# A change to a kernel

A Trainium2 kernel in raw Bass. Each change is traced through the code before it is run; then its result is given, and at the end why.

## The inputs

From the reference program:

~~~python
kernel_name = 'mk_prb_d1_jaxref_r4_3f738c'
~~~

The reference program's inputs, by name, type and shape:

~~~text
L0_attn_hidden_states: float32 [2, 1024, 1024]
L0_attn_q_weight: float32 [1024, 1024]
L0_attn_q_scale: float32 [1024]
L0_attn_k_weight: float32 [256, 1024]
L0_attn_k_scale: float32 [256]
L0_attn_v_weight: float32 [256, 1024]
L0_attn_v_scale: float32 [256]
L0_attn_o_weight: float32 [1024, 1024]
L0_attn_o_scale: float32 [1024]
L0_ffn_gate_w: int32 [1024, 3584]
L0_ffn_gate_z: int32 [8, 3584]
L0_ffn_gate_s: float32 [8, 3584]
L0_ffn_up_w: int32 [1024, 3584]
L0_ffn_up_z: int32 [8, 3584]
L0_ffn_up_s: float32 [8, 3584]
L0_ffn_down_w: int32 [3584, 1024]
L0_ffn_down_z: int32 [28, 1024]
L0_ffn_down_s: float32 [28, 1024]
~~~

## The kernel

This version passes the check below. Parts that the changes do not touch are left out, as marked.

~~~python
import concourse.bass as bass
from concourse import mybir
from contextlib import ExitStack
P = 128
T, H = 2048, 1024
S = 1024
KT = H // P
I = 3584
IT = I // P
PAIRS = IT // 2
D = 32
FQ, FK = 8, 2
NC = T // 512
NX = T // P
EPS = 1e-5
FMAX = 3.4028234663852886e38
XS = 256.0
QB = 4096.0
MU = 16384.0
UNITS, STEPS = 32, 512
LEAD = 25
EARLY = 14
TILES = 3 * IT
HALVES = 2
RING = 4
FLOOR = 2.0 ** -60
RMAX = bass.bass_isa.ReduceOp.max
def round_of(u, kt):
    return 8 * u + kt
def duo_of(u, j, hp):
    return 8 * u + 2 * j + hp
def early_rows(c, p):
    n = 12 * c + p - 34
    return range(n, n + 1) if 0 <= n < EARLY else range(0)
GU_VISITS = 8 * IT
DN_VISITS = 2 * 2 * IT
HALF_VISITS = GU_VISITS + DN_VISITS
TURNS = (1, 2)
def gu_visit(hf, t, g):
    return HALF_VISITS * hf + 16 * (t // 2) + 2 * g + t % 2
def dn_visit(hf, oh, it, s):
    return HALF_VISITS * hf + GU_VISITS + 2 * IT * oh + 2 * it + s
DN_BLOCKS = 2 * (IT // 4)
HALF_BLOCKS = IT + DN_BLOCKS
def gu_block(hf, t):
    return HALF_BLOCKS * hf + t
def dn_block(hf, oh, q):
    return HALF_BLOCKS * hf + IT + (IT // 4) * oh + q
def block_visit(k):
    hf, j = k // HALF_BLOCKS, k % HALF_BLOCKS
    if j < IT:
        return gu_visit(hf, j, KT - 1)
    oh, q = (j - IT) // (IT // 4), (j - IT) % (IT // 4)
    return dn_visit(hf, oh, 4 * q + 3, 1)
class Tally:
    def __init__(self, sem):
        self.sem, self.base, self.n = sem, 0, 0
    def inc(self, ins):
        self.n += 1
        return ins.then_inc(self.sem, 1)
    def value(self):
        return self.base + self.n
    def enter(self, start, i, per):
        self.base, self.n = start + i * per, 0
    def leave(self, total):
        self.base, self.n = 0, total
def layer_kernel(nc, x, wq, sq, wk, sk, wv, sv, wo, so, gw, gz, gs, uw, uz, us, dw, dz, ds, out, zscr, wscr, yscr, kscr, vscr, rscr):
    f32, f16, i32 = mybir.dt.float32, mybir.dt.float16, mybir.dt.int32
    ALU = mybir.AluOpType
    ACT = mybir.ActivationFunctionType
    AX = mybir.AxisListType.X
    add, sub, mult, amin, amax, iseq = ALU.add, ALU.subtract, ALU.mult, ALU.min, ALU.max, ALU.is_equal
    ctx = ExitStack()
    with ctx:
        def sb(name, shape, dt=f32):
            return ctx.enter_context(nc.sbuf_tensor(name, shape, dt))
        def sem(name):
            return ctx.enter_context(nc.semaphore(name))
        xT = sb("xT", [P, 2, 2, KT, S], f16)
        zone = sb("zone", [P, 139 * 256])
        zone_a = zone[:, 0:64 * 256]
        zone_b = zone[:, 64 * 256:139 * 256]
        def view(zone, kb, words, dt=f32):
            v = zone[:, kb * 256:kb * 256 + words]
            return v if dt == f32 else v.bitcast(dt)
        x_all = view(zone_a, 0, 16384).rearrange("p (b n c) -> p b n c", b=2, n=16)
        def x_tile(i):
            c, j = i // 4, i % 4
            return x_all[:, c // 2, 4 * j:4 * j + 4, 256 * (c % 2):256 * (c % 2) + 256]
        def quarters(v):
            return v.rearrange("p (n c) -> p n c", n=4)
# ... lines 92 to 101 left out
        mask = view(zone_b, 68, 512)
        def output(p):
            return rv2[:, p, :] if p < 2 else outs[:, p % 3, :]
        qz = view(zone_a, 0, 16384, f16).rearrange("p (g h c) -> p g h c", g=16, h=2)
        vz = view(zone_b, 0, 4096).rearrange("p (g k d) -> p g k d", g=16, k=8)
        kz = view(zone_b, 16, 4096, f16).rearrange("p (n h c) -> p n h c", n=4, h=2)
        qst = view(zone_b, 0, 3072, f16).rearrange("p (n h c) -> p n h c", n=3, h=4)
        kst = view(zone_b, 16, 1024, f16).rearrange("p (n c) -> p n c", n=2)
        prob = view(zone_b, 24, 8192).rearrange("p (n c) -> p n c", n=8)
        num = view(zone_b, 56, 1024).rearrange("p (n c) -> p n c", n=2)
        den = view(zone_b, 60, 1024).rearrange("p (n c) -> p n c", n=2)
        vst = view(zone_b, 68, 512).rearrange("p (n k d) -> p n k d", n=2, k=8)
        duo = [view(zone_b, kb, 1024) for kb in (12, 20, 64)]
        zone_d = zone_b[:, 74 * 256:75 * 256]
        mxs = zone_d[:, 0:64].rearrange("p (n h c) -> p n h c", n=2, h=2)
        mtop = zone_d[:, 64:80]
        ones = zone_d[:, 80:112]
        dcp = zone_d[:, 112:144].rearrange("p (n c) -> p n c", n=2)
        woT = view(zone_b, 32, 4096, f16).rearrange("p (k c) -> p k c", k=KT)
        woraw = view(zone_b, 48, 2048).rearrange("p (n c) -> p n c", n=2)
        wosg = view(zone_b, 64, 1024, f16).rearrange("p (n c) -> p n c", n=2)
        yo2 = view(zone_b, 64, 1024).rearrange("p (n c) -> p n c", n=2)
        fino = view(zone_b, 68, 1024, i32).rearrange("p (n c) -> p n c", n=2)
        ro = view(zone_b, 0, 2048).rearrange("p (n c) -> p n c", n=4)
        snat_g = view(zone_b, 0, 1024)[0:IT, :].rearrange("t (g c) -> t g c", g=KT)
# ... lines 127 to 131 left out
        def x_half(hf):
            return xT[:, hf].rearrange("p h k t -> p (h k t)").bitcast(f32)
        def sums(hf, oh):
            return x_half(hf)[:, 4096 * oh:4096 * oh + 4096].rearrange("p (o c) -> p o c", o=4)
        def rows(hf, n):
            if hf == 0:
                return view(zone, 96 + 8 * (n % 2), 2048).rearrange("p (b c) -> p b c", b=4)
            return x_half(0)[:, 2048 * n:2048 * n + 2048].rearrange("p (b c) -> p b c", b=4)
# ... lines 140 to 147 left out
        sm = sb("sm", [P, 274])
        def cols(a, n):
            return sm[:, a:a + n]
        ssum, spar, cc = cols(0, 20), cols(20, 20), cols(40, 20)
# ... lines 152 to 154 left out
        cm, cmr, fac, gam = cols(140, 3), cols(143, 3), cols(146, 3), cols(149, 1)
# ... lines 156 to 162 left out
        ps = ctx.enter_context(nc.psum_tensor("ps", [P, 8, 512], f32))
        def bank16(b):
            return ps[:, b, :].bitcast(f16)
        def turn_bank(i):
            return 2 if i in (1, 3) else 6
        def output_bank(n):
            return n % 6 if n < 36 else 3 + n % 3
# ... lines 170 to 181 left out
        WSRC = [(wq, i * P) for i in range(FQ)] + [(wk, i * P) for i in range(FK)] + [(wv, i * P) for i in range(FK)]
        NW = len(WSRC)
        QKV = [10, 11] + list(range(10))
        block = ctx.enter_context(nc.Block())
        @block.sync
        def _(sp):
            def load_x(c):
                for i in range(4 * c, 4 * c + 4):
                    b, r0 = i // 8, (i % 8) * P
                    sp.dma_start(x_tile(i), quarters(x[b, r0:r0 + P, :])).then_inc(s[f"x_in{c}" if c else f"x_first{i}"], 16)
            def load_w(k):
                if k >= 8:
                    sp.wait_ge(s["sgn_done"], k - 7)
                    sp.wait_ge(s["abs_done"], k - 7)
                src, w0 = WSRC[QKV[k]]
                sp.dma_start(wraw[:, k % 8, :], src[w0:w0 + P, :]).then_inc(s[f"w_in{k % 8}"], 16)
# ... lines 198 to 216 left out
            def load_q(u):
                g, c0, buf = u // 2, 512 * (u % 2), u % 3
                for part, to in ((0, 0), (1, 32), (0, 64)):
                    for h in range(4):
                        sp.dma_start(qst[to:to + 32, buf, h, :], qz[32 * h:32 * h + 32, g, part, c0:c0 + 512]
                                     ).then_inc(s[f"q_in{buf}"], 16)
            def load_k(g):
                for part, to in ((0, 0), (0, 32), (1, 64)):
                    sp.dma_start(kst[to:to + 32, g % 2, :], kscr[g // 4, part, 32 * (g % 4):32 * (g % 4) + 32, :]
                                 ).then_inc(s[f"k_in{g % 2}"], 16)
            def load_v(g):
                sp.dma_start(vst[:, g % 2, :, :].rearrange("p k d -> p (k d)"), vscr[g, :, :]).then_inc(s[f"v_in{g % 2}"], 16)
            def load_m(u):
                sp.wait_ge(s["mrow_ok"], u + 1)
                for part in range(2):
                    sp.dma_start(qst[96 + part:97 + part, u % 3, :, :].rearrange("a h (q c) -> a (h q) c", q=4),
                                 mrow[:, u % 2, part, :]).then_inc(s[f"m_in{u % 3}"], 16)
            def store_kv(b):
                sp.dma_start(kscr[2 * b:2 * b + 2].rearrange("n h p c -> p n h c"), kz[:, 2 * b:2 * b + 2, :, :]
                             ).then_inc(s["kv_out"], 16)
                sp.dma_start(vscr[8 * b:8 * b + 8].rearrange("g p c -> p g c"),
                             vz[:, 8 * b:8 * b + 8, :, :].rearrange("p g k d -> p g (k d)")).then_inc(s["kv_out"], 16)
            def compact_sums(u):
                sp.wait_ge(s["evd_ok"], u + 1)
                for h in range(4):
                    sp.dma_start(dcp[32 * h:32 * h + 32, u % 2, :],
                                 den[32 * h:32 * h + 1, u % 2, :].rearrange("a (j i) -> a j i", i=16)
                                 ).then_inc(s[f"dc_in{u % 2}"], 16)
            def store_inverse(u):
                sp.wait_ge(s["rc_ok"], u + 1)
                sp.dma_start(rscr[u, :].rearrange("(p i) -> p i", i=16), dcp[:, u % 2, :]).then_inc(s["rs_out"], 16)
            def spread_inverse(u):
                sp.wait_ge(s["rs_out"], 16 * (u + 1))
                for h in range(4):
                    sp.dma_start(den[32 * h:32 * h + 32, u % 2, :], rscr[u, 512 * h:512 * h + 512].partition_broadcast(32)
                                 ).then_inc(s[f"rb_in{u % 2}"], 16)
            sp.wait_ge(s["lq_ok"], 20)
            sp.wait_ge(s["h2_ok"], 20)
            sp.wait_ge(s["v_out"], 4)
            store_kv(0)
            sp.wait_ge(s["kv_out"], 32)
            load_k(0)
            load_q(0)
            load_q(1)
            load_k(1)
            sp.wait_ge(s["lq_ok"], 40)
            sp.wait_ge(s["h2_ok"], 40)
            sp.wait_ge(s["v_out"], 8)
            store_kv(1)
            load_v(0)
            load_m(0)
            sp.wait_ge(s["kv_out"], 64)
            load_q(2)
            def preset_weights(n):
                t, m = n // 3, n % 3
                if n >= 4:
                    sp.wait_ge(s[f"weights{n % 4}"], 16 * (n // 4))
                sp.dma_start(wscr[t, m, :, :], zscr[t, m, :].partition_broadcast(P)).then_inc(s[f"preset{n % 4}"], 16)
            sp.wait_ge(s["z_out"], 16)
            for e in range(STEPS):
                u, k = e // 16, e % 16
                if e % 6 == 0 and e // 6 < TILES:
                    preset_weights(e // 6)
# ... lines 280 to 311 left out
            def load_block(k):
                hf, j, buf = k // HALF_BLOCKS, k % HALF_BLOCKS, k % RING
                if j < IT:
                    src = wscr[j, 0:2, :, :].rearrange("m p c -> p m c")
                    dst = ring[:, buf, :].rearrange("p (m c) -> p m c", m=2)
                else:
                    oh, q = (j - IT) // (IT // 4), (j - IT) % (IT // 4)
                    src = wscr[4 * q:4 * q + 4, 2, :, 512 * oh:512 * oh + 512].rearrange("t p c -> p t c")
                    dst = ring[:, buf, :].rearrange("p (t c) -> p t c", t=4)
                if k >= RING:
                    sp.wait_ge(s["second_pe"], block_visit(k - RING) + 1)
                sp.dma_start(dst, src).then_inc(s[f"wr_in{buf}"], 16)
            def store_y(ot, m0, b):
                for s2 in range(2):
                    sp.wait_ge(s["acc_ok"], m0 + s2 + 3)
                    sp.nop(nofuse=True)
                    sp.dma_start(yscr[bass.ds(ot, 1), :, b * S + s2 * 512:b * S + s2 * 512 + 512].rearrange("a p c -> p (a c)"),
                                 ro[:, 2 * b + s2, :]).then_inc(s[f"y_out{2 * b + s2}"], 16)
            def load_sums(hf, oh):
                src = yscr[4 * oh:4 * oh + 4, :, hf * S:(hf + 1) * S].rearrange("o p c -> p o c")
                sp.dma_start(sums(hf, oh), src).then_inc(s[f"y_in{2 * hf + oh}"], 16)
            def rows_of(of, hf, n):
                oh, th = n // 2, n % 2
                return of[hf, 512 * th:512 * th + 512, 512 * oh:512 * oh + 512].rearrange("(b p) c -> p b c", p=P)
            def load_rows(hf, n):
                sp.dma_start(rows(hf, n), rows_of(x, hf, n)).then_inc(s[f"xr_in{n % 2}"], 16)
            def store_rows(hf, n):
                sp.wait_ge(s["turn_ok"], 4 * (4 * hf + n) + 4)
                sp.dma_start(rows_of(out, hf, n), rows(hf, n)).then_inc(s["out_ok"], 16)
# ... lines 341 to 363 left out
            def turn_rows(j, n):
                sp.wait_ge(s["second_pe"], dn_visit(0, 1, IT - 1, 1) + 1)
                load_rows(0, n)
                load_rows(0, n + 1)
                load_block(gu_block(1, 2 * j + 2))
                load_block(gu_block(1, 2 * j + 3))
                store_rows(0, n)
                store_rows(0, n + 1)
                sp.wait_ge(s["out_ok"], 16 * (n + 2))
# ... lines 373 to 386 left out
        def _(pool):
            nc.gpsimd.memset(id32[:], 0.0).then_inc(s["ident"], 1)
            nc.gpsimd.memset(id16[:], 0.0).then_inc(s["ident"], 1)
            pool.wait_ge(s["ident"], 2)
            for m in (id32, id16):
                nc.gpsimd.affine_select(out=m[:], in_=m[:], compare_op=ALU.not_equal, fill=1.0, base=0,
                                        pattern=[[-1, P]], channel_multiplier=1).then_inc(s["ident"], 1)
            pool.wait_ge(s["cm_ok"], 1)
            nc.gpsimd.partition_all_reduce(cmr, cm, P, RMAX).then_inc(s["cmr_ok"], 1)
            pool.wait_ge(s["kv_out"], 32)
            nc.gpsimd.memset(kst[96:98, :, :], MU).then_inc(s["const_ok"], 1)
            pool.wait_ge(s["const_ok"], 1)
            nc.gpsimd.memset(ones, 1.0).then_inc(s["const_ok"], 1)
            def add_pair(u, j, hp):
                n, e = duo_of(u, j, hp), 16 * u + 4 * j + hp
                pool.wait_ge(s["exp_ok"], 2 * (e + 3))
                if n >= 3:
                    pool.wait_ge(s["dn_pe"], (n - 3) // 2 + 1)
                nc.gpsimd.tensor_tensor(duo[n % 3], prob[:, e % 8, :], prob[:, (e + 2) % 8, :], add).then_inc(s["sum_ok"], 1)
            def divide(u):
                pool.wait_ge(s[f"rb_in{u % 2}"], 64 * (u // 2 + 1))
                nc.gpsimd.tensor_tensor(num[:, u % 2, :], num[:, u % 2, :], den[:, u % 2, :], mult).then_inc(s["mu_ok"], 1)
            def tail_of(u):
                pool.wait_ge(s["oh_ok"], u + 1)
                c0 = 512 * (u % 2)
                nc.gpsimd.tensor_tensor(qz[:, u // 2, 1, c0:c0 + 512], num[:, u % 2, :], qz[:, u // 2, 0, c0:c0 + 512], sub
                                        ).then_inc(s["ol_ok"], 1)
            def add_weights(n):
                t, m = n // 3, n % 3
                pool.wait_ge(s[f"preset{n % 4}"], 16 * (n // 4 + 1))
                if m < 2:
                    src = (gw, uw)[m].rearrange("(g p) i -> p g i", p=P)[:, :, t * P:(t + 1) * P]
                    dst = wscr[t, m, :, :].rearrange("p (g c) -> p g c", g=KT)
                else:
                    src, dst = dw[t * P:(t + 1) * P, :], wscr[t, m, :, :]
                nc.gpsimd.dma_start(dst, src, accum_op=add, max_dma_last_dim=4096).then_inc(s[f"weights{n % 4}"], 16)
            for u in range(UNITS):
                for j in range(4):
# ... lines 425 to 433 left out
            for u in range(UNITS - 2, UNITS):
                divide(u)
                tail_of(u)
            pool.wait_ge(s["pmx_ok"], 1)
            nc.gpsimd.partition_all_reduce(pmr, pmx, P, RMAX).then_inc(s["pmr_ok"], 1)
            pool.wait_ge(s["pmx_ok"], 2)
            nc.gpsimd.partition_all_reduce(pmr2, pmx2, P, RMAX).then_inc(s["pmr_ok"], 1)
            for j in range(4):
                pool.wait_ge(s[f"y_out{j}"], 16 * FQ + 16)
            def split_hidden(hf, t):
                n = IT * hf + t
                pool.wait_ge(s["dve_ok"], gu_visit(hf, t, KT - 1) + 1)
                nc.gpsimd.tensor_copy(hT[:, t, 0, :], sil[:, t % 2, :]).then_inc(s["hi_ok"], 1)
                pool.wait_ge(s["hi_ok"], n + 1)
                nc.gpsimd.tensor_tensor(hT[:, t, 1, :], sil[:, t % 2, :], hT[:, t, 0, :], sub).then_inc(s["lo_ok"], 1)
            def add_attention(hf, oh, s2):
                pool.wait_ge(s["act_ok"], dn_visit(hf, oh, IT - 1, s2) + 1)
                pool.wait_ge(s[f"y_in{2 * hf + oh}"], 16)
                to = sums(hf, oh)[:, 2 * s2, :]
                nc.gpsimd.tensor_tensor(to, to, sil[:, s2, :], add).then_inc(s["add_ok"], 1)
            for hf in range(HALVES):
                for t in range(IT):
                    if hf == 1 and t == 24:
                        pool.wait_ge(s["out_ok"], 16 * 4)
                    split_hidden(hf, t)
                for oh in range(2):
# ... lines 460 to 462 left out
        def _(act):
            A = nc.scalar.activation
            def evac_high(i):
                act.wait_ge(s["xh_pe"], i + 1)
                A(xT[:, i // 8, 0, :, (i % 8) * P:(i % 8 + 1) * P], bank16(turn_bank(i)).rearrange("p (k c) -> p k c", k=KT),
                  ACT.Copy).then_inc(s["xh_out"], 1)
            def evac_low(i):
                act.wait_ge(s["xl_pe"], i + 1)
                A(xT[:, i // 8, 1, :, (i % 8) * P:(i % 8 + 1) * P], bank16(turn_bank(i) + 1).rearrange("p (k c) -> p k c", k=KT),
                  ACT.Copy).then_inc(s["xl_out"], 1)
            def signs(k):
                act.wait_ge(s[f"w_in{k % 8}"], 16 * (k // 8 + 1))
                if k >= 2:
                    act.wait_ge(s["wT_pe"], k - 1)
                A(wsg[:, k % 2, :], wraw[:, k % 8, :], ACT.Sign).then_inc(s["sgn_done"], 1)
            def evac_weights(k):
                f = QKV[k]
                act.wait_ge(s["wT_pe"], k + 1)
                A(wT[:, :, f * P:(f + 1) * P], bank16(4 + k % 2).rearrange("p (k c) -> p k c", k=KT),
                  ACT.Copy).then_inc(s["wT_out"], 1)
            def deviation(c):
                act.wait_ge(s["stat_ok"], c + 1)
                A(sd_, ve, ACT.Sqrt).then_inc(s["std_ok"], 1)
            def high(i):
                act.wait_ge(s["xc_ok"], i + 1)
                if i >= 2:
                    act.wait_ge(s["xh_pe"], i - 1)
                    act.wait_ge(s["l_ok"], i - 1)
                A(quarters(hst[:, i % 2, :]), x_tile(i), ACT.Copy, scale=fl[:, i:i + 1]).then_inc(s["h_ok"], 1)
            signs(0)
            signs(1)
# ... lines 494 to 512 left out
            def evac_output(c, p):
# ... lines 514 to 520 left out
                elif c:
                    act.wait_ge(s["lq_ok"], 10 * c)
                A(output(p), ps[:, output_bank(n), :], ACT.Copy, scale=cc[:, QKV[p]:QKV[p] + 1]).then_inc(s["y_ok"], 1)
                if n >= 1:
                    act.wait_ge(s["r_ok"], n)
                act.wait_ge(s["y_ok"], n + 1)
                A(mask, output(p), ACT.Abs, scale=0.0).then_inc(s["mask_ok"], 1)
            def head(c, p):
                f, b, s2 = QKV[p], c // 2, c % 2
                act.wait_ge(s["r_ok"], 12 * c + p + 1)
                if (c, f) == (0, 8):
                    act.wait_ge(s["z_out"], 16)
                z, f0, k = (qz, b * 8 + f, 0) if f < 8 else (kz, b * 2 + (f - 8), 1)
                A(z[:, f0, 0, s2 * 512:(s2 + 1) * 512], output(p), ACT.Copy, scale=fac[:, k:k + 1]).then_inc(s["h2_ok"], 1)
            def evac_turned_values(c):
                b, s2 = c // 2, c % 2
                if c == 0:
                    act.wait_ge(s["z_ok"], 1)
                for fv in range(2):
                    act.wait_ge(s["v_pe"], 2 * c + fv + 1)
                    src = ps[:, 6 + fv, :].rearrange("p (t g d) -> p g t d", t=4, g=4)
                    A(vz[:, b * 8 + fv * 4:b * 8 + fv * 4 + 4, 4 * s2:4 * s2 + 4, :], src, ACT.Copy,
                      scale=fac[:, 2:3]).then_inc(s["v_out"], 1)
            act.wait_ge(s["fac_ok"], 1)
            for c in range(NC):
                i = 4 * (c + 1)
                for p in range(12):
# ... lines 548 to 553 left out
                                signs(k + 1)
                            evac_weights(k)
                    if p == 4:
                        evac_turned_values(c)
                    if c + 1 < NC:
                        if p == 1:
                            deviation(c + 1)
                        elif p == 5:
                            high(i)
                            high(i + 1)
                        elif p == 6:
                            evac_high(i)
                        elif p == 7:
                            evac_low(i)
                            evac_high(i + 1)
                            high(i + 2)
                        elif p == 8:
                            evac_low(i + 1)
                            high(i + 3)
                        elif p == 9:
                            evac_high(i + 2)
                        elif p == 10:
                            evac_low(i + 2)
                            evac_high(i + 3)
                        elif p == 11:
                            evac_low(i + 3)
                head(c, 11)
            def exp_step(e):
                if e >= 8:
                    u, kt = (e - 8) // 16, (e - 8) % 16 // 2
                    act.wait_ge(s["pv_pe"], round_of(u, kt) + 1)
                    act.wait_ge(s["sum_ok"], duo_of(u, kt // 2, e % 2) + 1)
                for m in (2 * e, 2 * e + 1):
                    act.wait_ge(s["st_pe"], m + 1)
                    A(prob[:, e % 8, m % 2 * 512:(m % 2 + 1) * 512], ps[:, 3 + m % 3, :], ACT.Exp,
                      scale=gam[:, 0:1]).then_inc(s["exp_ok"], 1)
            def evacuate_values(u):
                act.wait_ge(s["pv_pe"], round_of(u, 7) + 1)
                if u >= 2:
                    act.wait_ge(s["ol_ok"], u - 1)
                A(num[:, u % 2, :], ps[:, 6, :], ACT.Copy).then_inc(s["ev_ok"], 1)
            def evacuate_sums(u):
                act.wait_ge(s["dn_pe"], 4 * u + 4)
                if u >= 2:
                    act.wait_ge(s["mu_ok"], u - 1)
                A(den[:, u % 2, :], ps[:, 7, :], ACT.Copy).then_inc(s["evd_ok"], 1)
            def head_of(u):
                act.wait_ge(s["mu_ok"], u + 1)
                c0 = 512 * (u % 2)
                A(qz[:, u // 2, 0, c0:c0 + 512], num[:, u % 2, :], ACT.Copy).then_inc(s["oh_ok"], 1)
            act.wait_ge(s["kv_out"], 64)
            exp_step(0)
            for e in range(STEPS):
                u, k = e // 16, e % 16
                if e + 1 < STEPS:
                    exp_step(e + 1)
                if k == 1 and u:
                    evacuate_values(u - 1)
                if k == 5 and u:
                    evacuate_sums(u - 1)
                if k == 10 and u >= 2:
                    head_of(u - 2)
            evacuate_values(UNITS - 1)
# ... lines 617 to 628 left out
            def act_oproj(ot, m0):
                for s2 in range(2):
                    act.wait_ge(s["o_pe"], m0 + s2 + 1)
                    act.wait_ge(s["acc_ok"], m0 + s2 + 1)
                    act.nop(nofuse=True)
                    A(yo2[:, s2, :], ps[:, s2, :], ACT.Copy,
                      scale=cc[:, bass.ds(ot + 12, 1)]).then_inc(s["yo_ok"], 1)
            for b in range(2):
                with act.Fori(0, FQ) as ot:
                    act_oproj(ot, ot * 2 + 16 * b)
            act.wait_ge(s["acc_ok"], 2 + 32)
            def act_gate(hf, t, g):
# ... lines 641 to 643 left out
                if g < KT - 1:
                    A(pair, pair, ACT.Copy, scale=tab[:, t, 0, g:g + 1]).then_inc(s["act_ok"], 1)
                else:
                    if IT * hf + t >= 2:
# ... lines 648 to 650 left out
                    A(sil[:, s2, :].rearrange("p (a c) -> p a c", a=2), pair, ACT.Silu,
                      scale=tab[:, t, 0, g:g + 1]).then_inc(s["act_ok"], 1)
            def act_down(hf, oh, it, s2):
                o = 4 * oh + 2 * s2
                pair = ps[:, 4 * s2:4 * s2 + 2, :]
                act.wait_ge(s["first_pe"], dn_visit(hf, oh, it, s2) + 1)
                if it < IT - 1:
                    A(pair, pair, ACT.Copy, scale=dtab[:, it, o:o + 1]).then_inc(s["act_ok"], 1)
                else:
                    act.wait_ge(s["lo_ok"], IT * (hf + 1))
                    if oh:
                        act.wait_ge(s["add_ok"], 4 * hf + s2 + 1)
                    A(sil[:, s2, :].rearrange("p (a c) -> p a c", a=2), pair, ACT.Copy,
                      scale=dtab[:, it, o:o + 1]).then_inc(s["act_ok"], 1)
            for hf in range(HALVES):
                for j in range(PAIRS):
# ... lines 667 to 674 left out
        def _(dve):
            V = nc.vector
            ch = Tally(s["chain"])
            def settle():
                dve.wait_ge(s["chain"], ch.value())
            def magnitude(k):
                f = QKV[k]
                dve.wait_ge(s[f"w_in{k % 8}"], 16 * (k // 8 + 1))
                V.tensor_reduce(ssum[:, f:f + 1], wraw[:, k % 8, :], AX, add,
                                apply_absolute_value=True).then_inc(s["abs_done"], 1)
            def moments(tiles):
                for i in tiles:
                    ch.inc(V.bn_stats(bn[:, i, 0:6], x_tile(i)[:, 0:2, :]))
                    ch.inc(V.bn_stats(bn[:, i, 6:12], x_tile(i)[:, 2:4, :]))
            def statistics(c):
                settle()
                for i in range(4 * c, 4 * c + 4):
                    ch.inc(V.bn_aggr(mv[:, i, :], bn[:, i, :]))
                settle()
                b4 = slice(4 * c, 4 * c + 4)
                V.tensor_scalar(ve, mv[:, b4, 1], EPS, None, add).then_inc(s["stat_ok"], 1)
                ch.inc(V.tensor_scalar(fl[:, b4], mv[:, b4, 1], 0.0, 0.0, mult, iseq))
                ch.inc(V.tensor_scalar(mark[:, b4], mv[:, b4, 0], 0.0, None, mult))
                settle()
                ch.inc(V.tensor_scalar(fl[:, b4], fl[:, b4], XS, None, mult))
# ... lines 700 to 713 left out
            def normalise(tiles):
                for i in tiles:
                    j = i % 4
                    V.tensor_scalar(x_tile(i), x_tile(i), mv[:, i, 0:1], rs[:, j:j + 1], sub, mult
                                    ).then_inc(s["norm_ok"], 1)
                for i in tiles:
                    dve.wait_ge(s["norm_ok"], i + 1)
                    V.tensor_scalar(x_tile(i), x_tile(i), 64.0, -64.0, amin, amax).then_inc(s["xc_ok"], 1)
            def low(i):
                dve.wait_ge(s["h_ok"], i + 1)
                if i >= 2:
                    dve.wait_ge(s["xl_pe"], i - 1)
                V.scalar_tensor_tensor(quarters(lst[:, i % 2, :]), x_tile(i), fl[:, i:i + 1], quarters(hst[:, i % 2, :]),
                                       mult, sub).then_inc(s["l_ok"], 1)
# ... lines 728 to 747 left out
            def channel_scales(a, b):
                ch.inc(V.tensor_scalar(cc[:, a:b], ssum[:, a:b], 1.0 / H, 1e-8, mult, amax))
                settle()
                ch.inc(V.tensor_tensor(cc[:, a:b], cc[:, a:b], spar[:, a:b], mult))
                settle()
                ch.inc(V.tensor_scalar(cc[:, a:b], cc[:, a:b], FMAX, -FMAX, amin, amax))
                settle()
# ... lines 755 to 773 left out
            def guard(y, r, f):
                ch.inc(V.tensor_scalar(r, y, 1e6, -1e6, amin, amax))
                ch.inc(V.tensor_scalar(f, y, 0.0, 0.0, mult, iseq))
                settle()
                dve.nop(nofuse=True)
                return V.copy_predicated(r, f, y)
            def guard_output(c, p):
                n = 12 * c + p
                dve.wait_ge(s["y_ok"], n + 1)
                if n:
                    dve.wait_ge(s["r_ok"], n)
                ch.inc(V.tensor_scalar(clamped, output(p), 1e6, -1e6, amin, amax))
                settle()
                dve.wait_ge(s["mask_ok"], n + 1)
                dve.nop(nofuse=True)
                V.copy_predicated(output(p), mask.bitcast(i32), clamped).then_inc(s["r_ok"], 1)
            def tail(c, p):
                f, b, s2 = QKV[p], c // 2, c % 2
                dve.wait_ge(s["h2_ok"], 10 * c + p - 1)
                z, f0, k = (qz, b * 8 + f, 0) if f < 8 else (kz, b * 2 + (f - 8), 1)
                V.scalar_tensor_tensor(z[:, f0, 1, s2 * 512:(s2 + 1) * 512], output(p), fac[:, k:k + 1],
                                       z[:, f0, 0, s2 * 512:(s2 + 1) * 512], mult, sub).then_inc(s["lq_ok"], 1)
            def row_max(i):
                u = i // 16
                if i % 16 == 0 and u >= 2:
                    dve.wait_ge(s["top_ok"], u - 1)
                for half in range(2):
                    dve.wait_ge(s["s_pe"], 2 * i + half + 1)
                    V.tensor_reduce(mxs[:, u % 2, half, i % 16:i % 16 + 1], ps[:, (2 * i + half) % 3, :], AX, amax).then_inc(s["max_ok"], 1)
            def top_max(u):
                dve.wait_ge(s["max_ok"], 32 * u + 32)
                V.tensor_reduce(mtop, mxs[:, u % 2, :, :].rearrange("p h c -> p c h"), AX, amax).then_inc(s["top_ok"], 1)
            def split_rows(u):
                dve.wait_ge(s["m_pe"], u + 1)
                m = ps[0:16, 7, 0:P]
                ch.inc(V.tensor_scalar(mrow[:, u % 2, 0, :], m, -1.0 / MU, None, mult))
                settle()
                V.scalar_tensor_tensor(mrow[:, u % 2, 1, :], m, -1.0 / MU, mrow[:, u % 2, 0, :], mult, sub).then_inc(s["mrow_ok"], 1)
            def invert(u):
                dve.wait_ge(s[f"dc_in{u % 2}"], 64 * (u // 2 + 1))
                V.reciprocal(dcp[:, u % 2, :], dcp[:, u % 2, :]).then_inc(s["rc_ok"], 1)
            for c in range(NC):
                i = 4 * (c + 1)
                for p in range(12):
# ... lines 818 to 821 left out
                        elif p == 1:
                            moments((i + 2, i + 3))
                            statistics(c + 1)
                        elif p == 2:
                            inverse_deviation(c + 1)
                            normalise((i, i + 1))
                        elif p == 3:
                            normalise((i + 2, i + 3))
                        elif 6 <= p < 10:
                            low(i + p - 6)
                    for r in early_rows(c, p - 1) if p else ():
                        row_max(r)
                    guard_output(c, p)
                    if p >= 3:
                        tail(c, p - 1)
                tail(c, 11)
                for r in early_rows(c, 11):
                    row_max(r)
            for i in range(EARLY, LEAD):
                row_max(i)
                if i == 15:
                    top_max(0)
                if i == 17:
                    split_rows(0)
            for e in range(STEPS):
                u, k = e // 16, e % 16
                if e + LEAD < STEPS:
                    row_max(e + LEAD)
                if k == 6 and u + 1 < UNITS:
                    top_max(u + 1)
                if k == 7 and u + 1 < UNITS:
                    split_rows(u + 1)
                if k == 10 and u:
                    invert(u - 1)
            wo_sem = [s["wo_in0"], s["wo_in1"]]
            def output_magnitude(i):
                dve.wait_ge(wo_sem[i % 2], 16 * (i // 2 + 1))
                V.tensor_reduce(ssum[:, 12 + i:13 + i], woraw[:, i % 2, :], AX, add,
                                apply_absolute_value=True).then_inc(s["woabs_ok"], 1)
# ... lines 861 to 883 left out
            def limited(table, sizes, wide, mask):
                ch.inc(V.scalar_tensor_tensor(sizes, table, -1.0, table, mult, amax))
                settle()
                ch.inc(V.tensor_tensor(mask, sizes, wide, ALU.is_lt))
                settle()
                dve.nop(nofuse=True)
                ch.inc(V.copy_predicated(table, mask, wide))
                settle()
# ... lines 892 to 931 left out
            def dve_oproj(ot, m0, b):
                for s2 in range(2):
                    dve.wait_ge(s["yo_ok"], m0 + s2 + 3)
                    dve.wait_ge(s[f"y_out{2 * b + s2}"], ot * 16 + 16)
                    dve.wait_ge(s["acc_ok"], m0 + s2 + 1)
                    guard(yo2[:, s2, :], ro[:, 2 * b + s2, :], fino[:, s2, :]).then_inc(s["acc_ok"], 1)
# ... lines 938 to 943 left out
            def dve_up(hf, t, g):
                v, s2 = gu_visit(hf, t, g), t % 2
                pair = ps[:, 4 * s2 + 2:4 * s2 + 4, :]
                dve.wait_ge(s["second_pe"], v + 1)
                if g < KT - 1:
                    V.tensor_scalar(pair, pair, tab[:, t, 1, g:g + 1], None, mult).then_inc(s["dve_ok"], 1)
                else:
                    dve.wait_ge(s["act_ok"], v + 1)
                    h = sil[:, s2, :].rearrange("p (a c) -> p a c", a=2)
                    V.scalar_tensor_tensor(h, pair, tab[:, t, 1, g:g + 1], h, mult, mult).then_inc(s["dve_ok"], 1)
            def dve_down(hf, oh, it, s2):
                o = 4 * oh + 2 * s2 + 1
                pair = ps[:, 4 * s2 + 2:4 * s2 + 4, :]
                dve.wait_ge(s["second_pe"], dn_visit(hf, oh, it, s2) + 1)
                if it < IT - 1:
                    V.tensor_scalar(pair, pair, dtab[:, it, o:o + 1], None, mult).then_inc(s["dve_ok"], 1)
                else:
                    dve.wait_ge(s[f"y_in{2 * hf + oh}"], 16)
                    to = sums(hf, oh)[:, 2 * s2 + 1, :].rearrange("p (a c) -> p a c", a=2)
                    V.scalar_tensor_tensor(to, pair, dtab[:, it, o:o + 1], to, mult, add).then_inc(s["dve_ok"], 1)
            def dve_turn(hf, n, s2):
                m, th = 4 * hf + n, n % 2
                dve.wait_ge(s[f"xr_in{n % 2}"], 16 * (n // 2 + 1) if hf == 0 else 16 * 4)
                for b in range(4):
                    i = 8 * hf + 4 * th + b
                    dve.wait_ge(s["turn_pe"], 4 * m + b + 1)
                    V.scalar_tensor_tensor(rows(hf, n)[:, b, :], ps[:, 4 * s2 + b, :], mark[:, i:i + 1], rows(hf, n)[:, b, :],
                                           add, add).then_inc(s["turn_ok"], 1)
            for hf in range(HALVES):
                for j in range(PAIRS):
# ... lines 974 to 986 left out
        def _(pe):
            MM = nc.tensor.matmul
            TR = nc.tensor.transpose
            pe.wait_ge(s["ident"], 4)
            def turn_weights(k):
                pe.wait_ge(s["sgn_done"], k + 1)
                if k >= 2:
                    pe.wait_ge(s["wT_out"], k - 1)
                for t in range(KT):
                    last = TR(bank16(4 + k % 2)[:, t * P:(t + 1) * P], wsg[:, k % 2, t * P:(t + 1) * P], id16[:])
                last.then_inc(s["wT_pe"], 1)
            def turn_high(i):
                pe.wait_ge(s["h_ok"], i + 1)
                if i >= 2:
                    pe.wait_ge(s["xh_out"], i - 1 if i < 4 else i)
                for t in range(KT):
                    last = TR(bank16(turn_bank(i))[:, t * P:(t + 1) * P], hst[:, i % 2, t * P:(t + 1) * P], id16[:])
                last.then_inc(s["xh_pe"], 1)
            def turn_low(i):
                pe.wait_ge(s["l_ok"], i + 1)
                if i >= 2:
                    pe.wait_ge(s["xl_out"], i - 1 if i < 4 else i)
                for t in range(KT):
                    last = TR(bank16(turn_bank(i) + 1)[:, t * P:(t + 1) * P], lst[:, i % 2, t * P:(t + 1) * P], id16[:])
                last.then_inc(s["xl_pe"], 1)
            def project(c, p):
                n, b2, s2, f = 12 * c + p, c // 2, c % 2, QKV[p]
                if c == 0:
                    pe.wait_ge(s["wT_out"], NW if p >= 4 else p + 1)
                if p == 0:
                    pe.wait_ge(s["xh_out"], 4 * (c + 1))
                    pe.wait_ge(s["xl_out"], 4 * (c + 1))
                if n >= 6:
                    pe.wait_ge(s["y_ok"], n - 5 if c < 3 else n - 2)
                for kt in range(KT):
                    for part in range(2):
# ... lines 1023 to 1026 left out
            def turn_values(c):
                for fv in range(2):
                    pe.wait_ge(s["r_ok"], 12 * c + fv + 1)
                    pe.wait_ge(s["xh_out" if fv == 0 else "xl_out"], 4 * (c + 1))
                    for t in range(4):
                        last = TR(ps[:, 6 + fv, t * P:(t + 1) * P], rv2[:, fv, t * P:(t + 1) * P], id32[:])
                    last.then_inc(s["v_pe"], 1)
            def row_scores(i, half):
                u = i // 16
                if i % 16 == 0 and half == 0:
                    pe.wait_ge(s[f"q_in{u % 3}"], 192 * (u // 3 + 1))
                    if u % 2 == 0:
                        pe.wait_ge(s[f"k_in{u // 2 % 2}"], 48 * (u // 4 + 1))
                c = 2 * i + half
                if c >= 3:
                    pe.wait_ge(s["max_ok"], c - 2)
                MM(ps[:, c % 3, :], qst[0:96, u % 3, i % 16 // 4, i % 4 * P:(i % 4 + 1) * P],
                   kst[0:96, u // 2 % 2, half * 512:(half + 1) * 512], start=True, stop=True).then_inc(s["s_pe"], 1)
            def maxima_rows(u):
                pe.wait_ge(s["top_ok"], u + 1)
                if u >= 2:
                    pe.wait_ge(s["evd_ok"], u - 1)
                TR(ps[0:16, 7, 0:P], mtop, id32[:]).then_inc(s["m_pe"], 1)
            def key_scores(m):
                e, a = m // 2, m % 2
                u, kt, hp = e // 16, e % 16 // 2, e % 2
                if m % 32 == 0:
                    pe.wait_ge(s[f"m_in{u % 3}"], 32 * (u // 3 + 1))
                if m >= 3:
                    pe.wait_ge(s["exp_ok"], m - 2)
                MM(ps[:, 3 + m % 3, :], kst[0:98, u // 2 % 2, kt * P:(kt + 1) * P],
                   qst[0:98, u % 3, 2 * hp + a, :], start=True, stop=True).then_inc(s["st_pe"], 1)
            def values(u, kt):
                pe.wait_ge(s["exp_ok"], 2 * (16 * u + 2 * kt + 2))
                if kt == 0:
                    if u % 2 == 0:
                        pe.wait_ge(s[f"v_in{u // 2 % 2}"], 16 * (u // 4 + 1))
                    if u:
                        pe.wait_ge(s["ev_ok"], u)
                for h in range(4):
                    last = MM(ps[32 * h:32 * h + 32, 6, :], vst[:, u // 2 % 2, kt, :],
                              prob[:, (2 * kt + h // 2) % 8, h % 2 * 512:(h % 2 + 1) * 512], start=(kt == 0), stop=(kt == 7))
                last.then_inc(s["pv_pe"], 1)
            def pair_sums(u, j):
                n = duo_of(u, j, 0)
                pe.wait_ge(s["sum_ok"], n + 2)
                if j == 0:
                    pe.wait_ge(s["mrow_ok"], min(u + 2, UNITS))
                    if u:
                        pe.wait_ge(s["evd_ok"], u)
                for h in range(4):
                    last = MM(ps[32 * h:32 * h + 32, 7, :], ones, duo[(n + h // 2) % 3][:, h % 2 * 512:(h % 2 + 1) * 512],
                              start=(j == 0), stop=(j == 3))
                last.then_inc(s["dn_pe"], 1)
# ... lines 1081 to 1090 left out
            for c in range(NC):
                i = 4 * (c + 1)
                for p in range(12):
# ... lines 1094 to 1099 left out
                    if c + 1 < NC:
                        if p == 6:
                            pe.wait_ge(s["v_out"], 2 * c + 2)
                            turn_high(i)
                        elif 7 <= p < 10:
                            turn_low(i + p - 7)
                            turn_high(i + p - 6)
                        elif p == 10:
                            turn_low(i + 3)
                    for r in early_rows(c, p):
                        row_scores(r, 0)
                        row_scores(r, 1)
            pe.wait_ge(s["y_ok"], 12 * NC)
            pe.wait_ge(s["v_out"], 2 * NC)
            for i in range(EARLY, LEAD):
                for half in range(2):
                    row_scores(i, half)
                if i == 17:
                    maxima_rows(0)
                if i == 21:
                    pe.wait_ge(s["const_ok"], 2)
                    for m in range(3):
                        key_scores(m)
            for e in range(STEPS):
                u, k = e // 16, e % 16
                if e + LEAD < STEPS:
                    row_scores(e + LEAD, 0)
                if 2 * e + 3 < 2 * STEPS:
                    key_scores(2 * e + 3)
                if e + LEAD < STEPS:
                    row_scores(e + LEAD, 1)
                if 2 * e + 4 < 2 * STEPS:
                    key_scores(2 * e + 4)
                if e % 4 == 2:
                    values(u, k // 2 - 1)
# ... lines 1135 to 1161 left out
            def pe_oproj(ot, m0, b):
                for s2 in range(2):
                    pe.wait_ge(s["yo_ok"], m0 + s2 + 1)
                    pe.nop(nofuse=True)
                    for kt in range(KT):
                        for part in range(2):
                            last = MM(ps[:, s2, :], woT[:, kt, bass.ts(ot, P)],
                                      qz[:, 8 * b + kt, part, s2 * 512:(s2 + 1) * 512],
                                      start=(kt == 0 and part == 0), stop=(kt == KT - 1 and part == 1))
                    last.then_inc(s["o_pe"], 1)
# ... lines 1172 to 1204 left out
            def pe_turn(hf, n, s2, visits):
                oh, th = n // 2, n % 2
                pe.wait_ge(s["act_ok"], visits)
                pe.wait_ge(s["dve_ok"], visits)
                pe.wait_ge(s["add_ok"], 4 * hf + 2 * oh + 2)
                if hf == 1 and n >= 2:
                    pe.wait_ge(s["turn_ok"], 4 * (4 + n - 1))
                for b in range(4):
                    c0 = (4 * th + b) * P
                    for o in range(4):
                        last = TR(ps[:, 4 * s2 + b, o * P:(o + 1) * P], sums(hf, oh)[:, o, c0:c0 + P], id32[:])
                    last.then_inc(s["turn_pe"], 1)
# ... lines 1217 to 1234 left out
_INS = ['L0_attn_hidden_states', 'L0_attn_q_weight', 'L0_attn_q_scale', 'L0_attn_k_weight', 'L0_attn_k_scale',
# ... lines 1236 to 1238 left out
def kernel(**inputs):
# ... lines 1240 to 1245 left out
    for name in _INS:
        a = _np.ascontiguousarray(inputs[name])
        arrays[f"in_{name}_dram"] = a
        args.append(nc.dram_tensor(f"in_{name}_dram", a.shape, _mybir.dt.from_np(a.dtype), kind="ExternalInput").ap())
    args.append(nc.dram_tensor("out_0_dram", (2, 1024, 1024), _mybir.dt.float32, kind="ExternalOutput").ap())
    args.append(nc.dram_tensor("zero_points", (28, 3, 1024), _mybir.dt.float16, kind="Internal").ap())
    args.append(nc.dram_tensor("dequantised", (28, 3, 128, 1024), _mybir.dt.float16, kind="Internal").ap())
    args_kv = [nc.dram_tensor("keys", (4, 2, 128, 1024), _mybir.dt.float16, kind="Internal").ap(),
               nc.dram_tensor("values", (16, 128, 256), _mybir.dt.float32, kind="Internal").ap(),
               nc.dram_tensor("inverse_sums", (32, 2048), _mybir.dt.float32, kind="Internal").ap()]
    args.append(nc.dram_tensor("attention", (8, 128, 2048), _mybir.dt.float32, kind="Internal").ap())
# ... lines 1257 to 1260 left out
~~~

## The check

Each version is built for the chip and then run in the instruction-level simulator with its race detector on. The run must end, and the outputs must be finite and agree with the reference within bounds. A version can fail by a data race, a semaphore race, a deadlock, NaN or inf, wrong values, a read of memory that it has not written, or a refusal by the build. The simulator fills memory that was never written with NaN and refuses most reads of bytes that still belong to an earlier tile.

## Change 1, to the kernel above

~~~diff
--- before.py
+++ after.py
@@ -19,7 +19,6 @@
 MU = 16384.0
 UNITS, STEPS = 32, 512
 LEAD = 25
-EARLY = 14
 TILES = 3 * IT
 HALVES = 2
 RING = 4
@@ -29,9 +28,14 @@
     return 8 * u + kt
 def duo_of(u, j, hp):
     return 8 * u + 2 * j + hp
+EARLY_ROWS = {(2, 10): 1, (2, 11): 1}
+EARLY_ROWS.update({(3, p): 2 if p < 9 else 1 for p in range(12)})
+EARLY = sum(EARLY_ROWS.values())
 def early_rows(c, p):
-    n = 12 * c + p - 34
-    return range(n, n + 1) if 0 <= n < EARLY else range(0)
+    n = sum(k for at, k in EARLY_ROWS.items() if at < (c, p))
+    return range(n, n + EARLY_ROWS.get((c, p), 0))
+def prob_slot(e):
+    return (e + 2) % 8
 GU_VISITS = 8 * IT
 DN_VISITS = 2 * 2 * IT
 HALF_VISITS = GU_VISITS + DN_VISITS
@@ -259,12 +263,12 @@
             load_q(0)
             load_q(1)
             load_k(1)
+            load_m(0)
             sp.wait_ge(s["lq_ok"], 40)
             sp.wait_ge(s["h2_ok"], 40)
             sp.wait_ge(s["v_out"], 8)
+            load_v(0)
             store_kv(1)
-            load_v(0)
-            load_m(0)
             sp.wait_ge(s["kv_out"], 64)
             load_q(2)
             def preset_weights(n):
@@ -402,7 +406,7 @@
                 pool.wait_ge(s["exp_ok"], 2 * (e + 3))
                 if n >= 3:
                     pool.wait_ge(s["dn_pe"], (n - 3) // 2 + 1)
-                nc.gpsimd.tensor_tensor(duo[n % 3], prob[:, e % 8, :], prob[:, (e + 2) % 8, :], add).then_inc(s["sum_ok"], 1)
+                nc.gpsimd.tensor_tensor(duo[n % 3], prob[:, prob_slot(e), :], prob[:, prob_slot(e + 2), :], add).then_inc(s["sum_ok"], 1)
             def divide(u):
                 pool.wait_ge(s[f"rb_in{u % 2}"], 64 * (u // 2 + 1))
                 nc.gpsimd.tensor_tensor(num[:, u % 2, :], num[:, u % 2, :], den[:, u % 2, :], mult).then_inc(s["mu_ok"], 1)
@@ -563,29 +567,30 @@
                             high(i + 1)
                         elif p == 6:
                             evac_high(i)
+                            high(i + 2)
                         elif p == 7:
                             evac_low(i)
                             evac_high(i + 1)
-                            high(i + 2)
+                            high(i + 3)
                         elif p == 8:
                             evac_low(i + 1)
-                            high(i + 3)
+                            evac_high(i + 2)
                         elif p == 9:
-                            evac_high(i + 2)
-                        elif p == 10:
                             evac_low(i + 2)
                             evac_high(i + 3)
-                        elif p == 11:
+                        elif p == 10:
                             evac_low(i + 3)
                 head(c, 11)
             def exp_step(e):
+                if e == 6:
+                    act.wait_ge(s["kv_out"], 64)
                 if e >= 8:
                     u, kt = (e - 8) // 16, (e - 8) % 16 // 2
                     act.wait_ge(s["pv_pe"], round_of(u, kt) + 1)
                     act.wait_ge(s["sum_ok"], duo_of(u, kt // 2, e % 2) + 1)
                 for m in (2 * e, 2 * e + 1):
                     act.wait_ge(s["st_pe"], m + 1)
-                    A(prob[:, e % 8, m % 2 * 512:(m % 2 + 1) * 512], ps[:, 3 + m % 3, :], ACT.Exp,
+                    A(prob[:, prob_slot(e), m % 2 * 512:(m % 2 + 1) * 512], ps[:, 3 + m % 3, :], ACT.Exp,
                       scale=gam[:, 0:1]).then_inc(s["exp_ok"], 1)
             def evacuate_values(u):
                 act.wait_ge(s["pv_pe"], round_of(u, 7) + 1)
@@ -601,7 +606,7 @@
                 act.wait_ge(s["mu_ok"], u + 1)
                 c0 = 512 * (u % 2)
                 A(qz[:, u // 2, 0, c0:c0 + 512], num[:, u % 2, :], ACT.Copy).then_inc(s["oh_ok"], 1)
-            act.wait_ge(s["kv_out"], 64)
+            A(cols(152, 1), gam, ACT.Exp, scale=0.0)
             exp_step(0)
             for e in range(STEPS):
                 u, k = e // 16, e % 16
@@ -831,6 +836,10 @@
                             low(i + p - 6)
                     for r in early_rows(c, p - 1) if p else ():
                         row_max(r)
+                        if r == 15:
+                            top_max(0)
+                    if (c, p) == (3, 11):
+                        split_rows(0)
                     guard_output(c, p)
                     if p >= 3:
                         tail(c, p - 1)
@@ -839,10 +848,6 @@
                     row_max(r)
             for i in range(EARLY, LEAD):
                 row_max(i)
-                if i == 15:
-                    top_max(0)
-                if i == 17:
-                    split_rows(0)
             for e in range(STEPS):
                 u, k = e // 16, e % 16
                 if e + LEAD < STEPS:
@@ -1065,7 +1070,7 @@
                         pe.wait_ge(s["ev_ok"], u)
                 for h in range(4):
                     last = MM(ps[32 * h:32 * h + 32, 6, :], vst[:, u // 2 % 2, kt, :],
-                              prob[:, (2 * kt + h // 2) % 8, h % 2 * 512:(h % 2 + 1) * 512], start=(kt == 0), stop=(kt == 7))
+                              prob[:, prob_slot(2 * kt + h // 2), h % 2 * 512:(h % 2 + 1) * 512], start=(kt == 0), stop=(kt == 7))
                 last.then_inc(s["pv_pe"], 1)
             def pair_sums(u, j):
                 n = duo_of(u, j, 0)
@@ -1109,17 +1114,16 @@
                     for r in early_rows(c, p):
                         row_scores(r, 0)
                         row_scores(r, 1)
-            pe.wait_ge(s["y_ok"], 12 * NC)
-            pe.wait_ge(s["v_out"], 2 * NC)
+                    if (c, p) == (3, 9):
+                        pe.wait_ge(s["v_out"], 2 * NC)
+                        maxima_rows(0)
             for i in range(EARLY, LEAD):
                 for half in range(2):
                     row_scores(i, half)
-                if i == 17:
-                    maxima_rows(0)
-                if i == 21:
-                    pe.wait_ge(s["const_ok"], 2)
-                    for m in range(3):
-                        key_scores(m)
+            pe.wait_ge(s["y_ok"], 12 * NC)
+            pe.wait_ge(s["const_ok"], 2)
+            for m in range(3):
+                key_scores(m)
             for e in range(STEPS):
                 u, k = e // 16, e % 16
                 if e + LEAD < STEPS:
~~~

### Trace

1. The diff, in order.
 - `EARLY_ROWS`/`early_rows`: row scores per projection step, PSUM banks 0-2, `s_pe`, `max_ok`.
 - `prob_slot`: rotates the eight `prob` slots by two.
 - SP: `load_m(0)` moves before the `lq_ok` 40 wait (`qst` rows 96-97), and `load_v(0)` moves before `store_kv(1)` (`vst`).
 - `add_pair`: new prob indices.
 - ACT: `high`, `evac_high` and `evac_low` move earlier (`hst`, turn banks).
 - `exp_step`: the `kv_out` 64 wait moves from before step 0 to `e == 6`; a dummy Exp writes `cols(152, 1)`.
 - DVE: `top_max(0)` and `split_rows(0)` move into the c = 3 projection loop.
 - `values`: new prob index.
 - PE: `maxima_rows(0)` moves to (3,9); the `y_ok` 48 and `const_ok` waits move after the rows.

2. Row counts. (2,10) gives row 0 and (2,11) row 1. (3,0) gives rows 2,3; (3,6) gives 14,15; (3,8) gives 18,19; (3,9), (3,10) and (3,11) give 20, 21 and 22. `EARLY` is 2+18+3 = 23, and rows 23 and 24 follow the loop. First use of banks 0-2 stays at (2,10)/(2,11), as before. At c = 3 the outputs use `3 + n % 3`, so they stay clear of banks 0-2.

3. Can two rows per step deadlock PE and DVE? Row 19's second half is c = 39 and waits `max_ok` 37, which is row 18's first half. DVE reads it at p = 9, after `guard_output(3, 8)`, which needs `y_ok` 45 and hence the output of step 8. `project` is partly left out, and so is its call site, but its sole use of step 8 belongs with that step ahead of the row scores, so the pair advances. Rows 2,3 need `max_ok` 5 at most, which DVE supplies at (3,1). The wait resolves.

4. Maxima. Row 15 is scored at (3,6) and DVE reduces it at p = 7, then runs `top_max(0)`. PE at (3,9) waits `v_out` 8, so bank 7 has been evacuated, then `top_ok` 1. `split_rows(0)` at DVE (3,11) waits `m_pe` 1, already on its way from (3,9). There is no cycle. The placement of `mrow` is in lines left out.

5. `load_m(0)` writes `qst` buffer 0, KiB 0-4 of zone_b, which is `vz` groups 0-3. `sp.wait_ge(s["kv_out"], 32)` already ended their store. `mrow_ok` 1 needs only buffers 0 and 1 of `qst`, both loaded earlier. `load_v(0)` writes `vst` at KiB 68, the bytes of `mask`. `h2_ok` 40 requires `head(3, 11)`, which waits `r_ok` 48, so the last masked copy is done; `vscr[0]` was written by `store_kv(0)`. Both moves are ordered.

6. The turn pipeline for tiles i to i+3. `high(i+2)` at ACT p = 6 needs `xh_pe` i+1 (PE `turn_high(i)` at p = 6) and `l_ok` i+1 (DVE `low(i)` at p = 6). `high(i+3)` at p = 7 needs `xh_pe` i+2 and `l_ok` i+2, both made at p = 7. PE `turn_high(i+3)` at p = 9 needs `xh_out` i+3, from ACT p = 8. `evac_low(i+3)` at p = 10 needs `turn_low(i+3)` at PE p = 10. The `hst` reuse still carries its two waits, so this hunk holds.

7. `exp_step`. `prob` starts at KiB 24, 4 KiB per slot. Slots 0 and 1 (KiB 24-32) are `kz` n = 2,3, which `store_kv(1)` reads. Step 0 now takes slot 2 (KiB 32) and step 5 slot 7; step 6 takes slot 0 behind `kv_out` 64. Could slots 2-7 meet projection buffers still read by `tail(3, 11)`? `key_scores(0)` follows `row_scores(24, 1)`, c = 49, which waits `max_ok` 47: row 23, issued on DVE after `tail(3, 11)`. The Trainium skill's PSUM page states VectorE's queue is strict FIFO, so that read precedes. The prob writes are ordered. Consumers in `values` and `add_pair` use the same mapping.

8. The moved wait also guarded whatever follows `exp_ok`. Which other writers relied on it? `add_pair(0, 0, 0)` has n = 0, e = 0 and waits `s["exp_ok"], 2 * (e + 3)`, i.e. 6, which is steps 0, 1 and 2. It then writes `duo[0]`, `view(zone_b, 12, 1024)`: KiB 12-16.

9. Who else holds those bytes? `vz = view(zone_b, 0, 4096)` covers KiB 0-16, 1 KiB per group, so KiB 12-16 is groups 12-15. `store_kv(1)` reads `vz[:, 8 * b:8 * b + 8, :, :]` with b = 1, groups 8-15. That DMA is complete only at `kv_out` 64; the DMA page of the Trainium skill makes the full completion count the sign that data has landed.

10. Does anything else carry `kv_out` 64 to Pool before `exp_ok` 6? Steps 0-2 use key scores m = 0 to 5. These wait on `m_in0`, issued before `store_kv(1)`, and on `y_ok`, `const_ok` and `exp_ok`. PE rows 25 and 26 come in between; they belong to u = 1 and need no `q_in2`, the load that follows `kv_out` 64. Row 32 needs it, but only at e = 7. ACT meets `kv_out` 64 at e = 6, after `exp_ok` has reached 12. Pool's own printed wait is `kv_out` 32. For n < 3 there is no `dn_pe` wait.

11. One indirect path exists: `add_weights(0)` waits `preset0`, issued by SP after the `kv_out` 64 wait. Pool's loop body around `add_pair` is left out, so its place relative to the first `add_pair` is not visible. `add_pair` itself holds no such wait. In the old order every `exp_ok` came after `kv_out` 64, so none was needed there.

12. Remaining writes: `duo[1]` (KiB 20-24) is `kz` n = 1, stored by `kv_out` 32; `duo[2]` is at KiB 64, outside `vz`. The dummy Exp writes column 152; its other owners, if any, are left out. Key-score banks 3-5 wait `y_ok` 48, and bank 6 is free after `v_out` 8.

13. Weighing: deadlock and stale data close. The unclosed access is Pool's write of `duo[0]` against the DMA read of `vz` groups 12-15 in `store_kv(1)`, which no printed wait orders after the move to `e == 6`. The forecast is a data race in SBUF, with the unseen Pool loop as the remaining doubt.

Verdict before the run: it fails with a data race (chance of passing: 27 in 100).

### Result

The version failed with a data race.

~~~text
RaceCondition: Single-core race (core 0)
WRITE(zone) without proper synchronization with prior op READ(zone) that updates kv_out to 64, but this WRITE only waited on kv_out >= 32. The prior op is SDMA packets on HWDGE queue of SP (qSPDynamicHW) engines 0,1,2,3,4,5,6,7,8,9,10,11,12,13,14,15 (#72 on engine 0).
Prior Instruction I-143 :  SP DMACopy out=[dt.float32@values_set+262144:[[256, 128], [32768, 8], [1, 256]]] in=[dt.float32@zone_set+18432:[[35584, 128], [256, 8], [1, 256]]] queue=qSPDynamicHW mode=Copy oob_is_err=True cce_op=AluOpType.bypass single_packet=False ant_dge_precooked=True  update:S[kv_out]+=16
Current Instruction I-1554 :  PL TensorTensor wait:S[exp_ok]>=6 out=[dt.float32@zone_set+19456:[[35584, 128], [1, 1024]]] in=[dt.float32@zone_set+24576:[[35584, 128], [1, 1024]], dt.float32@zone_set+26624:[[35584, 128], [1, 1024]]] op=AluOpType.add  update:S[sum_ok]++1
~~~

## Trying a fix

Steps 8 to 10 found it: I-1554 is `add_pair(0, 0, 0)` writing `duo[0]` at `exp_ok` 6, while I-143 is the `vscr` half of `store_kv(1)`. Pool holds only `kv_out` 32. A wait for 64 in `add_pair` orders this write and keeps the early Exp steps.

~~~diff
--- before.py
+++ after.py
@@ -404,4 +404,6 @@
             def add_pair(u, j, hp):
                 n, e = duo_of(u, j, hp), 16 * u + 4 * j + hp
+                if n == 0:
+                    pool.wait_ge(s["kv_out"], 64)
                 pool.wait_ge(s["exp_ok"], 2 * (e + 3))
                 if n >= 3:
~~~

`kv_out` reaches 64 only when both DMAs of `store_kv(1)` have landed, so `duo[0]` and every later Pool write follow them. No deadlock is visible: SP reaches 64 from PE, ACT and DVE work plus `const_ok`-free loads, without `sum_ok`. The remaining doubt is a fault hidden behind this one, in the owners of `mrow` or column 152, which are left out. A pass is likely. Chance of passing: 83 in 100.

The patched version passed the check.

The run confirms that the missing order on `duo[0]` was the fault and that no second one hid behind it in the check; the patched version was not run on a chip. The patch cures the race. It gives up overlapping the first two pair sums with `store_kv(1)`. ACT's wait could instead move from `e == 6` to `e == 2`, at the price of holding back steps 2 to 5 (not run).

## Why change 1 failed

The rule, from the DMA page of the Trainium skill, is that a DMA's full completion count marks its data as landed; an engine that is not ordered after the DMA's reads may not overwrite the source.

Before the change, ACT's wait ahead of the first Exp step gave Pool that order through `exp_ok`, with no wait of Pool's own.

A chip could give wrong values too: engines and DMA run independently, so a late store could put pair sums into `vscr`.

The trace in hindsight. The forecast was right. Steps 8 to 10 decided it, and they hold.

Step 11's doubt about the left-out Pool loop is settled: the message reports that the write had waited only on `kv_out` 32, so no `preset0` path protected it. Step 3 rested partly on the left-out lines of `project`, and step 12 left the owners of column 152 open. The patched version passed with those parts untouched, so they raise no fault in the check.

To carry over. When a wait moves later inside one engine's stream, list every other engine that relied on that stream's increments, and for each access that can now come early compare its bytes with those of the accesses that the old wait covered, here the source of a DMA.
